# A change to a kernel

A Trainium2 kernel in raw Bass. Each change is traced through the code before it is run; then its result is given, and at the end why.

## The inputs

From the reference program:

~~~python
kernel_name = 'mk_metaformer_d4_conv_nhwc384_r4_c60a18'
~~~

The reference program's inputs, by name, type and shape:

~~~text
x: float32 [16, 16, 16, 96]
L0_conv_Wqkv: float32 [96, 288]
L0_conv_bqkv: float32 [288]
L0_conv_Wm: float32 [96, 96]
L0_conv_bm: float32 [96]
L0_conv_rel_table: float32 [49, 3]
L0_ffn_W1: float32 [384, 96]
L0_ffn_b1: float32 [384]
L0_ffn_W2: float32 [96, 384]
L0_ffn_b2: float32 [96]
L1_conv_w_qkv: float32 [96, 288]
L1_conv_w_out: float32 [96, 96]
L1_conv_b_out: float32 [96]
L1_ffn_gate_w: float32 [96, 4]
L1_ffn_gate_b: float32 [4]
L1_ffn_w1: float32 [4, 96, 384]
L1_ffn_b1: float32 [4, 384]
L1_ffn_w2: float32 [4, 384, 96]
L1_ffn_b2: float32 [4, 96]
L2_conv_w_pw1: float32 [96, 192]
L2_conv_star_scale: float32 [1]
L2_conv_star_bias: float32 [1]
L2_conv_w1: float32 [2, 8, 24, 24]
L2_conv_b1: float32 [2, 8, 24]
L2_conv_w2: float32 [2, 8, 24, 24]
L2_conv_b2: float32 [2, 8, 24]
L2_conv_w_pw2: float32 [192, 96]
L2_ffn_gate_w: float32 [96, 4]
L2_ffn_gate_b: float32 [4]
L2_ffn_w1: float32 [4, 96, 384]
L2_ffn_b1: float32 [4, 384]
L2_ffn_w2: float32 [4, 384, 96]
L2_ffn_b2: float32 [4, 96]
L3_conv_pwconv1_w: float32 [96, 192]
L3_conv_act1_scale: float32 [1]
L3_conv_act1_bias: float32 [1]
L3_conv_fc1_w: float32 [96, 24]
L3_conv_mlp_scale: float32 [1]
L3_conv_mlp_bias: float32 [1]
L3_conv_fc2_w: float32 [24, 768]
L3_conv_complex_weights: float32 [14, 8, 4, 2]
L3_conv_pwconv2_w: float32 [192, 96]
L3_ffn_gate_w: float32 [96, 4]
L3_ffn_gate_b: float32 [4]
L3_ffn_w1: float32 [4, 96, 384]
L3_ffn_b1: float32 [4, 384]
L3_ffn_w2: float32 [4, 384, 96]
L3_ffn_b2: float32 [4, 96]
~~~

## The kernel

This version passes the check below. Parts that the changes do not touch are left out, as marked.

~~~python
import numpy as np
import concourse.bass as bass
from concourse import mybir
from contextlib import ExitStack
F32 = mybir.dt.float32
F32R = mybir.dt.float32r
ALU = mybir.AluOpType
ACT = mybir.ActivationFunctionType
AX = mybir.AxisListType
P = 128
IMGS, HW, C = 16, 16, 96
TOK = IMGS * HW * HW
TILES = TOK // P
GT = 4
GROUPS = TILES // GT
GTOK = GT * P
HEADS, DH = 3, 32
QSCALE = DH ** -0.5
HID, EXP = 384, 4
# ... lines 20 to 36 left out
def program(nc, a, out):
    ctx = ExitStack()
    with ctx:
        def sb(name, shape, dt=F32):
            return ctx.enter_context(nc.sbuf_tensor(name, shape, dt))
        def sem(name):
            return ctx.enter_context(nc.semaphore(name))
        PS = ctx.enter_context(nc.psum_tensor("PS", [P, 8, 512], F32))
        def bank(i, n=512, rows=P):
            return PS[0:rows, i, 0:n]
        TB = bank(7, 512, C)
        GP = PS[:, 4, EXP * C:EXP * C + GT * 2 * EXP]
# ... lines 49 to 59 left out
        euler = sb("euler", [P, GT * EXP])
        XN = sb("XN", [P, GT, C])
        XH = [sb(f"XH{i}", [P, GTOK], F32R) for i in range(2)]
# ... lines 63 to 70 stand in the diff
        bm1 = sb("bm1", [P, 32])
        qT = sb("qT", [P, GTOK])
        V = sb("V", [P, GT, C])
        SC = sb("SC", [P, GT * HEADS * 64])
        mx = sb("mx", [P, HEADS * GT])
        PF = sb("PF", [P, HEADS, GT, P])
        PT = sb("PT", [P, HEADS, GTOK])
        sm = sb("sm", [P, HEADS * GT])
        rc = sb("rc", [P, HEADS * GT])
        OT = sb("OT", [C + 1, GTOK])
# ... lines 81 to 102 left out
        Y2 = sb("Y2", [P, FT, C])
        M1h = [sb(f"M1h{i}", [P, EXP * HID], F32R) for i in range(3)]
        M1l = [sb(f"M1l{i}", [P, EXP * HID], F32R) for i in range(3)]
# ... lines 106 to 111 stand in the diff
        GW = [sb(f"GW{i}", [P, 2 * EXP], F32R) for i in range(3)]
        gs = sb("gs", [P, GT, 2 * EXP])
        B2 = [sb(f"B2_{i}", [P, EXP, C]) for i in range(3)]
        GB = PF[:].rearrange("p h t j -> p (h t j)")[:, 0:GT * EXP * C].rearrange("p (t e c) -> p t e c", t=GT, e=EXP)
        H = [sb(f"H{i}", [P, CK, GTOK]) for i in range(2)]
# ... lines 117 to 136 left out
        BL, BK, BR = 8, 24, 32
# ... lines 138 to 140 left out
        hflat = [H[i][:, :, :].rearrange("p a b -> p (a b)") for i in range(2)]
        WID = (2 * P, MED)
        R, HH = ([hflat[0][:, o:o + GT * w].rearrange("p (t m) -> p t m", t=GT) for w in WID] for o in (0, 1024))
        XP = [hflat[0][:, o:o + 1152].rearrange("p (c i r n) -> p c i r n", c=2, i=2, r=2) for o in (2048, 3200)]
        O1 = hflat[0][:, 4352:4352 + 1152].rearrange("p (q n) -> p q n", q=4)
        Z = hflat[1][:, 4608:4608 + 1152].rearrange("p (c i r n) -> p c i r n", c=2, i=2, r=2)
        CL = hflat[1][:, 0:1152].rearrange("p (c n) -> p c n", c=2)
        ZX = hflat[1][:, 1152:2304].rearrange("p (c n) -> p c n", c=2)
        XF = [hflat[0][0:C, o:o + 1024].rearrange("p (c r i f) -> p c r i f", c=2, r=2, i=2) for o in (2048, 3200)]
        HA = hflat[0][:, 4352:4352 + GT * MED].rearrange("p (t m) -> p t m", t=GT)
        OF = [hflat[1][:, o:o + 1024].rearrange("p (c i n) -> p c i n", c=2, i=2) for o in (2304, 3840)]
        PF3 = hflat[1][:, 3456:3456 + 384].rearrange("p (i n) -> p i n", i=2)
        OU = hflat[1][:, 2304:2304 + 1152].rearrange("p (c i r n) -> p c i r n", c=2, i=2, r=2)
        PA = [hflat[1][:, o:o + GT * HEADS * 32] for o in (3072, 3456)]
        kT = hflat[0][:, 4608:4608 + HEADS * GTOK].rearrange("p (h t) -> p h t", h=HEADS)
        Y1 = [hflat[1][:, o:o + CH * FT * P].rearrange("p (c n) -> p c n", c=CH) for o in (0, CH * FT * P)]
        FX = hflat[1][:, 2 * CH * FT * P:2 * CH * FT * P + FT * C].rearrange("p (t c) -> p t c", t=FT)
# ... lines 158 to 164 stand in the diff
        YH = [hflat[0][:, o:o + CH * FT * P].rearrange("p (c n) -> p c n", c=CH) for o in (0, CH * FT * P)]
        cwx = sb("cwx", [112, 2 * NF])
        RB = sb("RB", [112, 3, 2 * HF])
# ... lines 168 to 181 left out
        RTm = sb("RTm", [C, 2, 4, NF])
        RT = [sb(f"RT{i}", [P, 4, C], F32R) for i in range(2)]
        MA = hflat[1][0:C, 0:1024].rearrange("p (q r n) -> p q r n", q=4, r=2)
# ... lines 185 to 191 stand in the diff
        xu = [sem(f"x_updated{i}") for i in range(8)]
        q_pe, k_pe, q_a, k_a, v_a, s_pe, sc_r, sc_a, mx_v, sub_v, exp_a = (
            sem(n) for n in ("q_pe", "k_pe", "q_a", "k_a", "v_a", "s_pe", "sc_r", "sc_a", "mx_v", "sub_v", "exp_a"))
        ptp_pe, pt_a, pt_v, tr_v, pv_pe, sum_v, rcp_v, nrm_v, ot_a, wo_pe = (
            sem(n) for n in ("ptp_pe", "pt_a", "pt_v", "tr_v", "pv_pe", "sum_v", "rcp_v", "nrm_v", "ot_a", "wo_pe"))
        ft_pe, fh_a, fl_v, fu_pe, y1_a, ab_v, gm1_v, gm2_v, g1_pe, g2_pe = (
            sem(n) for n in ("ft_pe", "fh_a", "fl_v", "fu_pe", "y1_a", "ab_v", "gm1_v", "gm2_v", "g1_pe", "g2_pe"))
        qs1_v, qs2_v, zero_p, y2_a = (sem(n) for n in ("qs1_v", "qs2_v", "zero_p", "y2_a"))
        fst_v, fag_p, fxn_p = (sem(n) for n in ("fst_v", "fag_p", "fxn_p"))
        cl_v, ge_a, fd_pe, y2_v = (sem(n) for n in ("cl_v", "ge_a", "fd_pe", "y2_v"))
        up_pe, gelu_a, dn_pe, gate_v, gexp_p, comb_v = (
            sem(n) for n in ("up_pe", "gelu_a", "dn_pe", "gate_v", "gexp_p", "comb_v"))
        part_v, row_d = sem("part_v"), sem("row_d")
        low_d = [sem(f"low_d{i}") for i in range(2)]
        h_pe, r_a, sq_a, h_v, dft_pe, xf_a, m1_pe, o1_a, m2_pe, z_a = (
            sem(n) for n in ("h_pe", "r_a", "sq_a", "h_v", "dft_pe", "xf_a", "m1_pe", "o1_a", "m2_pe", "z_a"))
        c_v, zx_p, o_v, fold_v, pp_pe, ps_a, id_pe = (sem(n) for n in ("c_v", "zx_p", "o_v", "fold_v", "pp_pe", "ps_a", "id_pe"))
        cw_pe, cw_a, w_pe, prod_v, y_p, pool_v, f1_pe, rt_a, rt_v, f2_pe, rt_pe, rt_x, le_a = (
            sem(n) for n in ("cw_pe", "cw_a", "w_pe", "prod_v", "y_p", "pool_v", "f1_pe", "rt_a", "rt_v", "f2_pe",
                             "rt_pe", "rt_x", "le_a"))
        cw_v, rt_h, sq2_a = sem("cw_v"), sem("rt_h"), sem("sq2_a")
        dc_a = sem("dc_a")
        stored, rt_m, gb_p, pad_v = (sem(n) for n in ("stored", "rt_m", "gb_p", "pad_v"))
# ... lines 215 to 236 left out
        def has(g, n, least=0, most=GROUPS - 1):
            return not isinstance(g, int) or least <= g + n <= most
        HALF = (slice(0, P // 2), slice(P // 2, P))
        def after(eng, s, value):
            if not (isinstance(value, int) and value <= 0):
                eng.wait_ge(s, value)
# ... lines 243 to 273 left out
        def _(sp):
            with nc.allow_non_contiguous_dma(reason="small weights"):
# ... lines 276 to 299 left out
                def stack(e, g):
                    p = g % 2
                    sp.wait_ge(lo_v, 8 * (2 + 2 * e) + g + 1)
                    for j in range(3):
                        if j > 0:
                            sp.dma_start(XS[p][j][0:C].bitcast(F32), XH[p][0:C, :].bitcast(F32)).then_inc(low_d[p], 16)
                        sp.dma_start(XS[p][j][C:P].bitcast(F32), XL[p][j * 32:j * 32 + 32, :].bitcast(F32)).then_inc(low_d[p], 16)
                expert_rows(0)
                for _ in range(1):
# ... lines 309 to 337 left out
                    for k in range(2):
                        for r in range(2):
                            for h in range(2):
                                rows = slice(64 * h + BR * k, 64 * h + BR * k + BK)
# ... lines 342 to 347 left out
                    for k in range(2):
                        for r in range(2):
                            for o in range(2):
                                rows, cols = (slice(64 * x + BR * k, 64 * x + BR * k + BK) for x in (r, o))
# ... lines 352 to 376 left out
            for g in range(GROUPS):
                sp.wait_ge(xu[7], g + 1)
# ... lines 379 to 382 left out
        def _(pool):
# ... lines 384 to 388 left out
            def normalise(m, eps, n, have, part, x, xn, turned, done):
                def rows(v):
# ... lines 391 to 403 left out
                pool.tensor_tensor(xn, x, rows(mean), ALU.subtract).then_inc(part, 1)
# ... lines 405 to 409 left out
                pool.tensor_tensor(xn, xn, rows(rs), ALU.mult).then_inc(done, 1)
# ... lines 411 to 418 left out
            def moe(phase, k, e):
                def body(g, p):
# ... lines 421 to 436 left out
                    if has(g, 0):
# ... lines 438 to 440 left out
                        pool.tensor_tensor(x, x, GB[:, :, 0, :], ALU.add).then_inc(xu[phase], 1)
# ... lines 442 to 485 left out
            mixer_walk(pool, mixer3, -1)
            moe(7, 6, 2)
        @block.scalar
# ... lines 489 to 500 stand in the diff
                act.dma_start(WM[1][C:C + 1, :], a["L1_conv_b_out"].rearrange("(a n) -> a n", a=1)).then_inc(watt, 16)
            def prep_hi(m, p, ups=None):
                act.wait_ge(tp_pe, m + 1)
                if ups is None:
                    after(act, xt_used, m - 1)
# ... lines 506 to 511 stand in the diff
                   .then_inc(fh_a, 1)
            def attention(phase, ka):
                bs = 32 if ka == 0 else 64
                def body(g, p):
# ... lines 516 to 521 stand in the diff
                            act.wait_ge(ptp_pe, 2 * g + u + 1)
                            act.activation(PTC[:, u * 6 * bs:(u + 1) * 6 * bs], bank(u, 6 * bs), ACT.Copy).then_inc(pt_a, 1)
# ... lines 524 to 529 stand in the diff
                        if ka == 1:
                            act.activation(OT[0:C, :].rearrange("c (r w q) -> c w r q", w=2, q=8),
                                           PS[0:C, 0:2, 0:GTOK // 2].rearrange("c w (r q) -> c w r q", q=8), ACT.Copy).then_inc(ot_a, 1)
# ... lines 533 to 554 stand in the diff
                        act.wait_ge(xt_used, m + 2)
                        act.activation(V[:].rearrange("p t c -> p (t c)"), bank(VW, GT * C), ACT.Copy).then_inc(v_a, 1)
                    if has(g, 3, 2, PREPS[phase]):
                        prep_hi(m + 3, 1 - p)
                attention_walk(act, body, ka)
            act.wait_ge(bias_v, 2)
            act.wait_ge(ms_v, 1)
            for h in range(HEADS):
                ins = act.activation(kT[C:P, h, :].rearrange("p (r j) -> p r j", j=32),
# ... lines 564 to 569 stand in the diff
                    c, u = j // 2, j % 2
                    act.wait_ge(fu_pe, 6 * q + j + 1)
                    after(act, ge_a, 3 * (q - 1))
                    act.activation(Y1[q % 2][:, c, u * 3 * P:(u + 1) * 3 * P], bank(j % 3, 3 * P), ACT.Identity,
                                   bias=b1c[:, c:c + 1]).then_inc(y1_a, 1)
            def ffn_out(q):
                act.wait_ge(fd_pe, 2 * q + 2)
                after(act, xu[1], q)
                act.activation(Y2[:].rearrange("p (u t) c -> p u (t c)", u=2), PS[:, 3:5, 0:3 * C], ACT.Copy).then_inc(y2_a, 1)
            ffn_y1(0)
            ffn_hi(1)
            for q in range(FG):
                if q + 1 < FG:
                    ffn_y1(q + 1)
                if q + 2 < FG:
# ... lines 585 to 590 stand in the diff
                    act.wait_ge(cl_v, 3 * q + c + 1)
                    after(act, fd_pe, 2 * (q - 1))
                    act.activation(YH[q % 2][:, c, :], Y1[q % 2][:, c, :], ACT.Gelu, scale=qs[:, 0:1]).then_inc(ge_a, 1)
            act.wait_ge(q_pe, 9)
            act.activation(qT[0:C, :], bank(0, 512, C), ACT.Copy, scale=QSCALE).then_inc(q_a, 1)
            act.wait_ge(k_pe, 9)
            act.activation(KT[0:C, :], bank(1, 512, C), ACT.Copy).then_inc(k_a, 1)
# ... lines 598 to 600 left out
            def moe(phase, k, e):
# ... lines 602 to 606 left out
                def body(g, p):
# ... lines 608 to 617 left out
                    if closing(g, phase) and phase == 5:
# ... lines 619 to 624 left out
                        mix_image(-1, 1, 0)
# ... lines 626 to 629 left out
            def mix_relu(kc, k, g):
# ... lines 631 to 634 left out
                for i in range(2):
                    if i == 1:
                        act.wait_ge(xt_used, 8 * k + g + 2)
                    ts = slice(2 * i, 2 * i + 2)
                    act.activation(R[kc][:, ts, :], bank(h_bank(kc, g, i), 2 * WID[kc]).rearrange("p (t m) -> p t m", t=2), ACT.Relu)\
                       .then_inc(r_a, 1)
            def mix_star(g, i):
                ts = slice(2 * i, 2 * i + 2)
                act.wait_ge(r_a, 2 * (8 + g + 1) + i + 1)
                act.activation(R[1][:, ts, :], R[1][:, ts, :], ACT.Square).then_inc(sq_a, 1)
# ... lines 645 to 648 left out
            def mix_square(g):
                for i in range(2):
                    ts = slice(2 * i, 2 * i + 2)
                    act.wait_ge(r_a, 2 * (g + 1) + i + 1)
                    act.activation(R[0][:, ts, :], R[0][:, ts, :], ACT.Square).then_inc(sq2_a, 1)
            def mix_spectrum(g, p):
                for n, j in enumerate(BY_IMAGE):
# ... lines 656 to 658 left out
                    act.activation(XP[1 - p][:, c, i, :, :], bank(dft_bank(g, j), 2 * FR).rearrange("p (r n) -> p r n", r=2), ACT.Copy,
                                   scale=SBc[0][:, 0:1]).then_inc(dc_a, 1)
# ... lines 661 to 663 left out
            def mix_image(g, p, i):
                act.wait_ge(dft_pe, 4 * (8 + g + 1) + 2 * i + 2)
                after(act, prod_v, 8 * g)
                act.activation(XF[1 - p][:, :, :, i, :], bank(dft3_bank(g, i), 512, C).rearrange("p (c r f) -> p c r f", c=2, r=2), ACT.Copy)\
                   .then_inc(xf_a, 2)
            def mix_out(kc, g):
# ... lines 670 to 672 left out
                act.activation(PF3, PS[:, PBK, 0:4 * C].rearrange("p (i n) -> p i n", i=2), ACT.Copy).then_inc(ps_a, 2)
# ... lines 674 to 695 left out
            def routing_relu(i, n=2):
                w = n // 2
                act.wait_ge(f1_pe, i + w)
                act.activation(hr[:, 0:n], TB[0:24, 0:n], ACT.Relu, scale=1.0 / (HW * HW)).then_inc(rt_a, w)
# ... lines 700 to 705 left out
            def routing_hi(i, p):
                act.wait_ge(rt_pe, i + 1)
                after(act, w_pe, 4 * (i - 1))
                for row in (0, 64):
                    ins = act.activation(RT[p][row:row + NF, :, :].rearrange("p q c -> p (q c)"),
                                         bank(route_bank(i), 4 * C, NF), ACT.Copy)
                ins.then_inc(rt_h, 1)
            def complex_weights():
                for j in range(4):
                    act.wait_ge(cw_pe, j + 1)
                    act.activation(CW[:, 2 * j * HF:2 * (j + 1) * HF], bank(CWB[j], 2 * HF, NF), ACT.Copy,
                                   scale=-1.0 if j == 3 else 1.0).then_inc(cw_a, 1)
# ... lines 718 to 720 left out
            def mixer3(g, p):
# ... lines 722 to 728 left out
                if has(g, -1):
                    mix_out(1, g - 1)
                if has(g, 1):
# ... lines 732 to 742 stand in the diff
        @block.vector
        def _(dve):
            for i in range(3):
                dve.memset(GBr[i][:, EXP:], 0.0)
# ... lines 747 to 752 stand in the diff
            dve.memset(onesf[:], 1.0).then_inc(ms_v, 1)
            def halves(hi, lo, src, count):
                dve.tensor_copy(hi, src).then_inc(split_v, 1)
                dve.wait_ge(split_v, count + 1)
                dve.tensor_tensor(lo, src, hi.bitcast(F32), ALU.subtract).then_inc(split_v, 1)
            def prep_stats(m, n, prev, this):
                if isinstance(n, int) and n >= GROUPS:
                    dve.wait_ge(this, n - GROUPS + 1)
                    n = n - GROUPS
                elif isinstance(prev, tuple):
# ... lines 763 to 765 left out
                after(dve, xn_p, m)
                for t in range(GT):
                    ins = dve.bn_stats(stats[:, t, :], xt(n, t))
# ... lines 769 to 774 stand in the diff
                    dve.tensor_reduce(pl[:, p, :], TB.rearrange("p (i n) -> p i n", i=2), AX.X, ALU.add).then_inc(pool_v, 1)
            def x6(q):
                return X[:, q * FT * C:(q + 1) * FT * C].rearrange("p (t c) -> p t c", t=FT)
# ... lines 778 to 782 left out
            def ffn_lo(q):
                dve.wait_ge(fh_a, q + 1)
                dve.tensor_tensor(FL[0:C, :].rearrange("p (u n) -> p u n", u=2), PS[0:C, FT_BANKS[min(q, 1)], 0:3 * P],
# ... lines 786 to 790 left out
            def attention(phase, ka, prev):
                bs = 32 if ka == 0 else 64
                scv = SC[:, 0:GT * HEADS * bs].rearrange("p (u j) -> p u j", j=bs)
                if ka == 0:
                    scu = SC[:, 0:GT * HEADS * bs].rearrange("p (a v j) -> p a v j", a=2, j=bs)
                    S = scores(0).rearrange("p u t h j -> p u (t h) j")
                    top = mx[:].rearrange("p (u v) -> p u v", u=2)
                else:
                    scu = SC[:, 0:GT * HEADS * bs].rearrange("p (t h j) -> p t h j", t=GT, j=bs)
                    S = scores(1)
                    top = mx[:].rearrange("p (t h) -> p t h", t=GT)
                upd = xu[phase]
                def body(g, p):
# ... lines 804 to 808 left out
                    if has(g, 1):
                        dve.wait_ge(s_pe, n + 2)
# ... lines 811 to 816 left out
                        dve.tensor_tensor(scu, S, top.unsqueeze(3).to_broadcast(list(S.shape)), ALU.subtract).then_inc(sub_v, 1)
# ... lines 818 to 820 left out
                    if has(g, 1):
# ... lines 822 to 826 left out
                        if ka == 1:
                            after(dve, ptp_pe, 2 * g + 2)
                            dve.tensor_tensor(PFC.rearrange("p (u j) -> p u j", j=bs), scv,
                                              rc[:].unsqueeze(2).to_broadcast([P, HEADS * GT, bs]), ALU.mult).then_inc(nrm_v, 1)
                        else:
# ... lines 832 to 835 left out
                            dve.transpose(PA[1 - p], SC[:, 0:GT * HEADS * bs]).then_inc(tr_v, 1)
                    if ka == 0 and isinstance(g, int):
# ... lines 838 to 841 left out
                        if g == 5:
                            weight_signs()
                            dve.wait_ge(xn_p, 8)
                            dve.wait_ge(xu[0], 2)
# ... lines 846 to 853 left out
                    if ka == 1 and isinstance(g, int) and g == GROUPS:
# ... lines 855 to 857 left out
            prep_stats(0, 0, (x_zero, 16), None)
            dve.wait_ge(w_bias, 48)
            for k in range(2):
                cols = slice(16 * k, 16 * k + 16)
                ins = dve.tensor_tensor(BI[C:P, :, cols], BI[C:P, :, cols], bm0[C:P, cols].unsqueeze(1).to_broadcast([P - C, HEADS, 16]), ALU.mult)
            ins.then_inc(bias_v, 1)
            dve.wait_ge(bias_v, 1)
            dve.tensor_tensor(BI[C:P], BI[C:P], bm1[C:P].unsqueeze(1).to_broadcast([P - C, HEADS, 32]), ALU.add).then_inc(bias_v, 1)
            dve.wait_ge(w_id, 16)
# ... lines 867 to 877 stand in the diff
            dve.tensor_copy(w1t[:], bank(1, HID, C)).then_inc(wt_v, 1)
            dve.wait_ge(wt_pe, 2)
            dve.tensor_copy(w2t[:], bank(2, CH * C).rearrange("p (c o) -> p c o", c=CH)).then_inc(wt_v, 1)
# ... lines 881 to 887 left out
            def weight_means():
                dve.wait_ge(wt_pe, 3)
                dve.tensor_scalar(gmean[:, 0:FG], bank(3, FG), 1.0 / (gs1 * C), None, ALU.mult)
                dve.tensor_scalar(gmean[:, 8:8 + FG], PS[:, 3, 16:16 + FG], 1.0 / (gs2 * HID), None, ALU.mult).then_inc(wt_v, 1)
            def weight_below():
                dve.wait_ge(wt_v, 5)
                for g in range(FG):
                    c1, c2 = slice(g * gs1, (g + 1) * gs1), slice(g * gs2, (g + 1) * gs2)
# ... lines 896 to 898 left out
            def weight_signs():
                dve.wait_ge(wt_v, 6)
                for g in range(FG):
                    c1, c2 = slice(g * gs1, (g + 1) * gs1), slice(g * gs2, (g + 1) * gs2)
# ... lines 903 to 906 left out
            def expert_weights(i):
# ... lines 908 to 910 left out
                halves(M1h[i][0:C], M1l[i][0:C], raw[0:C], EW[i])
# ... lines 912 to 933 left out
            def second_row(r):
                dve.wait_ge(g2_pe, 2 * r + 1)
                dve.tensor_reduce(gmx[:, 1:2], PS[0:1, 7, 256:256 + P], AX.X, ALU.max).then_inc(gm2_v, 1)
            def second_scale(r):
                dve.wait_ge(g2_pe, 2 * r + 2)
                dve.tensor_scalar(qe[:, 1:2], PS[:, 7, 384:385], QEPS, 1.0 / QB, ALU.add, ALU.mult).then_inc(qs2_v, 1)
# ... lines 940 to 945 left out
                dve.scalar_tensor_tensor(x6(r), Y2[:], qs[:, 1:2], x6(r), ALU.mult, ALU.add).then_inc(xu[1], 1)
            ffn_stats(2)
            for q in range(FG):
# ... lines 949 to 967 left out
                dve.tensor_reduce(gmx[:, 0:1], PS[0:1, 7, 0:P], AX.X, ALU.max).then_inc(gm1_v, 1)
# ... lines 969 to 976 left out
                dve.tensor_scalar(qe[:, 0:1], PS[:, 7, P:P + 1], QEPS, 1.0 / QB, ALU.add, ALU.mult).then_inc(qs1_v, 1)
# ... lines 978 to 991 left out
            def gating_head(b, m, b_layer):
                dve.wait_ge(xt_used, m + 1)
# ... lines 994 to 1088 left out
            def mix_x(kc, g, upd):
                dve.wait_ge(id_pe, 8 * kc + g + 1)
                dve.tensor_tensor(xg(g), xg(g), bank(IB[kc], GT * C), ALU.add).then_inc(upd, 1)
# ... lines 1092 to 1158 left out
            def mixer3(g, p):
# ... lines 1160 to 1173 left out
                if has(g, 3, 2, PREPS[6]):
                    prep_stats(m + 3, g + 3, xu[5], xu[6])
# ... lines 1176 to 1181 left out
                if prep:
                    prep_lo(m + 2, p, g + 2 if has(g, 2, 2) else None)
                if has(g, 0):
# ... lines 1185 to 1196 stand in the diff
            moe(7, 6, 2)
        @block.tensor
        def _(pe):
            def three(o, wh, wl, xh, xl):
# ... lines 1201 to 1213 stand in the diff
                if extra:
                    after(pe, *extra)
                for t in range(GT):
                    o = turned(m)[:, t * P:(t + 1) * P]
                    if windows:
                        o = o.rearrange("p (h r c) -> p r h c", h=2, r=8)
                    ins = pe.transpose(o, XN[:, t, :], ident[:])
                ins.then_inc(tp_pe, 1)
            def weight_turns():
                pe.wait_ge(wffn, 16 * 4)
                for c in range(CH):
                    ins = pe.transpose(PS[0:C, 1, c * P:(c + 1) * P], w1raw[:, c, :], ident[:])
                ins.then_inc(wt_pe, 1)
                for c in range(CH):
                    ins = pe.transpose(PS[:, 2, c * C:(c + 1) * C], w2raw[:, c * P:(c + 1) * P], ident[0:C, 0:C])
                ins.then_inc(wt_pe, 1)
            def weight_sums():
                pe.wait_ge(wt_v, 3)
                pe.matmul(PS[:, 3, 0:FG], onesf[0:C, :], gsum[0:C, 0:FG], start=True, stop=True)
                pe.matmul(PS[:, 3, 16:16 + FG], onesf[:], gsum2[:, 0:FG], start=True, stop=True).then_inc(wt_pe, 1)
            def ffn_turn(q):
                pe.wait_ge(fxn_p, q + 1)
                after(pe, fl_v, q)
                for t in range(FT):
                    ins = pe.transpose(PS[0:C, FT_BANKS[min(q, 1)].start + t // 3, (t % 3) * P:(t % 3 + 1) * P], FX[:, t, :], ident[:])
                ins.then_inc(ft_pe, 1)
            def ffn_up(q, j):
                c, u = j // 2, j % 2
                if j == 0:
                    pe.wait_ge(fl_v, q + 1)
                after(pe, y1_a, 6 * q + j - 2)
# ... lines 1245 to 1250 stand in the diff
                k = C + 1 if ka == 0 else C
                bs = 32 if ka == 0 else 64
                def body(g, p):
                    n, m = 8 * ka + g, 8 * ka + g
                    more = has(g, 1)
                    if ka == 0 and isinstance(g, int) and g == GROUPS - 1:
                        pe.wait_ge(q_a, GROUPS)
                        pe.wait_ge(k_a, GROUPS)
                        pe.wait_ge(ot_a, GROUPS - 1)
                        ffn_turn(0)
                    if more:
                        pe.wait_ge(q_a, n + 2)
                        pe.wait_ge(k_a, n + 2)
                        if has(g, 0):
                            pe.wait_ge(sub_v, n + 1)
                        if isinstance(g, int) and g == -1:
                            if ka == 0:
                                pe.wait_ge(bias_v, 3)
                                pe.wait_ge(bias_a, 1)
                        for t in range(GT):
                            for w in range(P // bs):
                                rows, ts = slice(w * bs, (w + 1) * bs), slice(t * P + w * bs, t * P + (w + 1) * bs)
                                if ka == 0:
                                    ins = pe.matmul(scores(0)[rows, t // 2, t % 2], qT[:, ts], kT[:, :, ts], start=True, stop=True)
                                else:
                                    for h in range(HEADS):
                                        hs = slice(h * DH, (h + 1) * DH)
                                        ins = pe.matmul(scores(1)[rows, t, h], qT[hs, ts], KT[hs, ts], start=True, stop=True)
                        ins.then_inc(s_pe, 1)
                    if has(g, 0):
                        pe.wait_ge(v_a, n + 1)
                        if ka == 1:
                            pe.wait_ge(nrm_v, n + 1)
                            after(pe, ot_a, n)
                            for u in range(2):
                                for v in range(2 * HEADS):
                                    for rows in HALF:
                                        o = (2 * HEADS * u + v) * bs
                                        ins = pe.matmul(PS[rows, u, v * bs:(v + 1) * bs], PFC[rows, o:o + bs], ident[rows, rows], start=True, stop=True)
# ... lines 1290 to 1292 left out
                    if has(g, -1):
                        if not has(g, 0):
                            pe.wait_ge(xu[phase], g - 1)
                        pe.wait_ge(ot_a, n)
                        for t in range(GT):
                            for rows in HALF:
# ... lines 1299 to 1304 stand in the diff
                        elif isinstance(g, int) and g == GROUPS - 1:
                            pe.wait_ge(fl_v, 1)
                        if not has(g, -1):
                            after(pe, ot_a, n)
                            if ka == 0:
                                pe.wait_ge(wt_v, 5)
                        for t in range(GT):
                            if ka == 1:
                                for w, keys in enumerate(HALF):
                                    for h in range(HEADS):
                                        rows = slice(h * DH, (h + 1) * DH)
                                        ins = pe.matmul(PS[rows, w, t * bs:(t + 1) * bs], V[keys, t, rows],
                                                        PTC[keys, (t * HEADS + h) * bs:(t * HEADS + h + 1) * bs], start=True, stop=True)
                            else:
                                for q in range(P // bs):
                                    keys = slice(q * bs, (q + 1) * bs)
                                    for h in range(HEADS):
                                        rows = slice(h * DH, (h + 1) * DH)
# ... lines 1323 to 1353 stand in the diff
                        pe.wait_ge(ot_a, GROUPS)
                        for j in range(6):
                            ffn_up(0, j)
                attention_walk(pe, body, ka)
            pe.wait_ge(w_id, 16)
            prep_turn(0)
# ... lines 1360 to 1362 left out
            pe.wait_ge(xu[0], GROUPS)
            def down(q, t):
# ... lines 1365 to 1367 left out
                for rows in HALF:
                    pe.matmul(PS[rows, 3 + t // 3, (t % 3) * C:(t % 3 + 1) * C], onesf[:, rows], b2bc[:], start=True, stop=False)
                for c in range(CH):
                    for rows in HALF:
                        ins = pe.matmul(PS[rows, 3 + t // 3, (t % 3) * C:(t % 3 + 1) * C],
                                        YH[q % 2][:, c, t * P + rows.start:t * P + rows.stop],
# ... lines 1374 to 1376 left out
            def second_max(r):
                pe.wait_ge(gm2_v, 2 * r + 1)
                pe.wait_ge(qs1_v, 2 * min(r + 2, FG) - 1)
                pe.transpose(PS[0:1, 7, 256:256 + P], am1[:, 1:2], ident[:]).then_inc(g2_pe, 1)
            def second_scale(r):
                pe.wait_ge(gm2_v, 2 * r + 2)
                pe.matmul(PS[:, 7, 384:385], onesf[0:1, :], gmx[:, 1:2], start=True, stop=True).then_inc(g2_pe, 1)
            def first_products():
                x = XH[0], XL[0]
                def weights(i):
# ... lines 1387 to 1398 stand in the diff
                if q == FG:
                    first_products()
                for t in range(FT):
                    if more:
# ... lines 1403 to 1408 left out
                    if t == 3:
# ... lines 1410 to 1413 left out
                        if q == FG - 1:
                            pe.wait_ge(fl_v, FG)
                            prep_turn(8, True)
                        if q < FG:
                            pe.wait_ge(gm1_v, 2 * q + 1)
                            after(pe, qs2_v, 2 * r + 1)
                            pe.transpose(PS[0:1, 7, 0:P], am1[:, 0:1], ident[:]).then_inc(g1_pe, 1)
                    if t == 5 and q < FG:
                        pe.wait_ge(gm1_v, 2 * q + 2)
                        pe.matmul(PS[:, 7, P:P + 1], onesf[0:1, :], gmx[:, 0:1], start=True, stop=True).then_inc(g1_pe, 1)
                    if output and t >= 3:
                        down(q - 1, t)
            prep_turn(9, True)
# ... lines 1427 to 1431 left out
            def moe(phase, k, e, busy):
                def up(b, p, lo, hi, turned=None):
                    for c in range(lo, hi):
                        if isinstance(b, int) and b == 8 * e:
                            if c == busy:
                                pe.wait_ge(xu[phase - 1], GROUPS)
                            if c == 5:
                                pe.wait_ge(lo_v, 8 * k + 2)
                        if c == 11 and turned is not None:
                            pe.wait_ge(lo_v, turned)
# ... lines 1442 to 1448 left out
                    for c in range(lo, hi):
                        rows, cs = slice(c % 3 * 32, c % 3 * 32 + 32), slice(c * P, (c + 1) * P)
                        pe.matmul(bank(UB[c]), M1h[e][rows, cs], XL[p][rows, :], start=False, stop=True).then_inc(up_pe, 1)
                def gate(b, p):
                    after(pe, gate_v, NGV * b - NGV + 1)
                    for t in range(GT):
                        ts, o = slice(t * P, (t + 1) * P), 2 * t * EXP
                        pe.matmul(GP[:, o:o + 2 * EXP], XH[p][0:C, ts], GW[e][0:C], start=True, stop=False)
                        ins = pe.matmul(GP[:, o:o + EXP], XL[p][0:C, ts], GW[e][0:C, 0:EXP], start=False, stop=True)
                    ins.then_inc(xt_used, 1)
                def down(b, g, p, t):
                    Y = bank(4 + t % 2, EXP * C)
                    if t == 0:
                        if isinstance(g, int) and g == 0:
                            pe.wait_ge(xu[phase - 1], GROUPS)
# ... lines 1464 to 1473 left out
                def body(g, p):
# ... lines 1475 to 1496 left out
                    if has(g, 1):
                        pe.wait_ge(lo_v, m + 2)
# ... lines 1499 to 1518 left out
            def mix_h(kc, k, g, p):
                m = 8 * k + g
                pe.wait_ge(lo_v, m + 2)
                for t in range(GT):
                    ts = slice(t * P, (t + 1) * P)
# ... lines 1524 to 1527 left out
                ins.then_inc(xt_used, 1)
# ... lines 1529 to 1566 left out
            def first_mlp(g, p):
                for c in range(2):
                    for r in range(2):
                        for h in range(2):
                            rows = slice(64 * h, 64 * h + 64)
# ... lines 1572 to 1640 left out
            def mixer3(g, p):
                def weights(order):
                    for n in order:
                        pe.matmul(bank(WB[n], 8 * HF, C), RT[p][:, BY_IMAGE[n], :], CWS[:], start=True, stop=True).then_inc(w_pe, 1)
# ... lines 1645 to 1650 left out
                if has(g, 0):
                    pe.wait_ge(rt_x, 2 if isinstance(g, int) and g == 0 else g + 1)
# ... lines 1653 to 1666 left out
                if has(g, -1):
                    if not has(g, 0):
                        pe.wait_ge(xu[6], g - 1)
# ... lines 1670 to 1740 left out
    both = np.stack([inv2, inv2 * np.array([1, -1])[:, None, None]], 0)
    k["k_idft"] = both.reshape(2, 2, P, P).transpose(2, 1, 0, 3).reshape(P, 4, P)
    return {n: np.ascontiguousarray(v, dtype=np.float32) for n, v in k.items()}
def bias_rows(table):
    c = np.stack(np.meshgrid(np.arange(4), np.arange(4), indexing="ij")).reshape(2, -1)
    d = (c[:, :, None] - c[:, None, :] + 3).transpose(1, 2, 0)
    rows = table[d[..., 0] * 7 + d[..., 1]].transpose(0, 2, 1)
# ... lines 1748 to 1761 left out
~~~

## The check

Each version is built for the chip and then run in the instruction-level simulator with its race detector on. The run must end, and the outputs must be finite and agree with the reference within bounds. A version can fail by a data race, a semaphore race, a deadlock, NaN or inf, wrong values, a read of memory that it has not written, or a refusal by the build. The simulator fills memory that was never written with NaN and refuses most reads of bytes that still belong to an earlier tile.

## Change 1, to the kernel above

~~~diff
--- before.py
+++ after.py
@@ -63,8 +63,9 @@
         XL = [sb(f"XL{i}", [P, GTOK], F32R) for i in range(2)]
         raw = sb("raw", [P, EXP * HID])
         onesf = sb("onesf", [P, P])
-        WAh = [sb(f"WAh{i}", [P, 3 * C], F32R) for i in range(2)]
-        WAl = [sb(f"WAl{i}", [P, 3 * C], F32R) for i in range(2)]
+        WAh = [sb(f"WAh{i}", [P, 2 * C], F32R) for i in range(2)]
+        WAl = [sb(f"WAl{i}", [P, 2 * C], F32R) for i in range(2)]
+        WV = [sb(f"WV{i}", [C + 1, C]) for i in range(2)]
         WM = [sb(f"WM{i}", [C + 1, C]) for i in range(2)]
         BI = sb("BI", [P, HEADS, 32])
         bm0 = sb("bm0", [P, 32])
@@ -106,6 +107,7 @@
         M2 = [sb(f"M2_{i}", [P, CK, C]) for i in range(3)]
         B1 = [sb(f"B1_{i}", [P, CK]) for i in range(3)]
         X4 = sb("X4", [P, GTOK], F32R)
+        xv0 = sb("xv0", [C + 1, GTOK])
         XS = [[XH[0][:], FHL[:, 0:GTOK], FHL[:, GTOK:2 * GTOK]], [XH[1][:], FHL[:, 2 * GTOK:3 * GTOK], X4[:]]]
         GWr = [sb(f"GWr{i}", [P, EXP]) for i in range(3)]
         GBr = [sb(f"GBr{i}", [P, 2 * EXP]) for i in range(3)]
@@ -158,7 +160,8 @@
         FT_BANKS = (slice(0, 2), slice(5, 7))
         def turned(m):
             return bank(5 if isinstance(m, int) and m in (8, 9) else 7, 512, C)
-        KB, QB1, VW = (4, 5), 4, 6
+        XV = [xv0[:], hflat[0][:, 2304:2304 + GTOK]]
+        QB01, KB, VW = (5, 4), (4, 5), 6
         KT = hflat[0][:, 4608:4608 + GTOK]
         PFC = PF[:].rearrange("p h t j -> p (h t j)")[:, 0:GT * HEADS * 64]
         PTC = PT[:].rearrange("p h t -> p (h t)")[:, 0:GT * HEADS * 64]
@@ -185,7 +188,7 @@
         MB = hflat[1][0:C, 1152:2176].rearrange("p (q r n) -> p q r n", q=4, r=2)
         xin, x_first, watt, wffn, wmoe, wfft = (sem(n) for n in ("xin", "x_first", "watt", "wffn", "wmoe", "wfft"))
         ms_p, ms_v, split_v = (sem(n) for n in ("ms_p", "ms_v", "split_v"))
-        w_id, w_qkv, w_bias, x_zero, bias_v, bias_a = (sem(n) for n in ("w_id", "w_qkv", "w_bias", "x_zero", "bias_v", "bias_a"))
+        w_id, w_qkv, w_bias, x_zero, bias_v, bias_a, xv_a = (sem(n) for n in ("w_id", "w_qkv", "w_bias", "x_zero", "bias_v", "bias_a", "xv_a"))
         wt_pe, wt_v, wm_s = sem("wt_pe"), sem("wt_v"), sem("wm_s")
         st_v, ag_p, xn_p = (sem(n) for n in ("st_v", "ag_p", "xn_p"))
         tp_pe, hi_a, lo_v, xt_used = (sem(n) for n in ("tp_pe", "hi_a", "lo_v", "xt_used"))
@@ -489,12 +492,15 @@
         def _(act):
             with nc.allow_non_contiguous_dma(reason="small weights"):
                 act.dma_start(ident[:], a["k_ident"]).then_inc(w_id, 16)
-                act.dma_start(raw[0:C, 0:3 * C], a["L0_conv_Wqkv"]).then_inc(w_qkv, 16)
-                act.dma_start(raw[C:C + 1, 0:3 * C], a["L0_conv_bqkv"].rearrange("(a n) -> a n", a=1)).then_inc(w_qkv, 16)
+                act.dma_start(raw[0:C, 0:2 * C], a["L0_conv_Wqkv"][:, 0:2 * C]).then_inc(w_qkv, 16)
+                act.dma_start(raw[C:C + 1, 0:2 * C], a["L0_conv_bqkv"].rearrange("(a n) -> a n", a=1)[:, 0:2 * C]).then_inc(w_qkv, 16)
                 act.dma_start(BI[C:P], a["L0_conv_rel_table"]).then_inc(w_bias, 16)
                 act.dma_start(bm0[C:P], a["k_bm0"]).then_inc(w_bias, 16)
                 act.dma_start(bm1[C:P], a["k_bm1"]).then_inc(w_bias, 16)
-                act.dma_start(raw[0:C, 3 * C:6 * C], a["L1_conv_w_qkv"]).then_inc(watt, 16)
+                act.dma_start(raw[0:C, 2 * C:4 * C], a["L1_conv_w_qkv"][:, 0:2 * C]).then_inc(watt, 16)
+                act.dma_start(WV[0][0:C, :], a["L0_conv_Wqkv"][:, 2 * C:3 * C]).then_inc(watt, 16)
+                act.dma_start(WV[0][C:C + 1, :], a["L0_conv_bqkv"].rearrange("(a n) -> a n", a=1)[:, 2 * C:3 * C]).then_inc(watt, 16)
+                act.dma_start(WV[1][0:C, :], a["L1_conv_w_qkv"][:, 2 * C:3 * C]).then_inc(watt, 16)
                 act.dma_start(WM[0][0:C, :], a["L0_conv_Wm"]).then_inc(watt, 16)
                 act.dma_start(WM[0][C:C + 1, :], a["L0_conv_bm"].rearrange("(a n) -> a n", a=1)).then_inc(watt, 16)
                 act.dma_start(WM[1][0:C, :], a["L1_conv_w_out"]).then_inc(watt, 16)
@@ -506,6 +512,9 @@
                 else:
                     act.wait_ge(up_pe, ups)
                 act.activation(XH[p][0:C, :], turned(m), ACT.Copy).then_inc(hi_a, 1)
+            def whole(m, p):
+                after(act, xt_used, m - 1)
+                act.activation(XV[p][0:C, :], turned(m), ACT.Copy).then_inc(xv_a, 1)
             def ffn_hi(q):
                 act.wait_ge(ft_pe, q + 1)
                 act.activation(FH[0:C, :].rearrange("p (u n) -> p u n", u=2), PS[0:C, FT_BANKS[min(q, 1)], 0:3 * P], ACT.Copy)\
@@ -516,6 +525,9 @@
                     n, m = 8 * ka + g, 8 * ka + g
                     if ka == 0 and isinstance(g, int) and g == GROUPS - 1:
                         ffn_hi(0)
+                    if has(g, 2, 1):
+                        act.wait_ge(lo_v, m + 3)
+                        whole(m + 2, p)
                     if has(g, 0) and ka == 1:
                         after(act, pv_pe, n)
                         for u in range(2):
@@ -524,6 +536,23 @@
                     if has(g, 1):
                         act.wait_ge(sub_v, n + 2)
                         act.activation(SC[:, 0:GT * HEADS * bs], SC[:, 0:GT * HEADS * bs], ACT.Exp).then_inc(exp_a, 1)
+                    def copy_keys():
+                        after(act, s_pe, n + 2)
+                        if ka == 1:
+                            act.wait_ge(q_pe, n + 3)
+                            act.activation(qT[0:C, :], bank(QB01[1], 512, C), ACT.Copy, scale=QSCALE).then_inc(q_a, 1)
+                        act.wait_ge(k_pe, n + 3)
+                        if ka == 1:
+                            act.activation(KT[0:C, :], bank(KB[1], 512, C), ACT.Copy).then_inc(k_a, 1)
+                        else:
+                            for h in range(HEADS):
+                                rows = slice(h * DH, (h + 1) * DH)
+                                ins = act.activation(kT[rows, h, :], PS[rows, KB[0], :], ACT.Copy)
+                            ins.then_inc(k_a, 1)
+                            act.wait_ge(q_pe, n + 3)
+                            act.activation(qT[0:C, :], bank(QB01[0], 512, C), ACT.Copy, scale=QSCALE).then_inc(q_a, 1)
+                    if ka == 0 and has(g, 2):
+                        copy_keys()
                     if has(g, 0):
                         act.wait_ge(pv_pe, n + 1)
                         after(act, wo_pe, n)
@@ -533,22 +562,8 @@
                         else:
                             act.activation(OT[0:C, :].rearrange("c (t q j) -> c q t j", t=GT, q=4),
                                            PS[0:C, 0:4, 0:GTOK // 4].rearrange("c q (t j) -> c q t j", t=GT), ACT.Copy).then_inc(ot_a, 1)
-                    if has(g, 2) and not (ka == 1 and isinstance(g, int) and g == -2):
-                        after(act, s_pe, n + 2)
-                        if ka == 1:
-                            act.wait_ge(q_pe, n + 3)
-                            act.activation(qT[0:C, :], bank(QB1, 512, C), ACT.Copy, scale=QSCALE).then_inc(q_a, 1)
-                        act.wait_ge(k_pe, n + 3)
-                        if ka == 1:
-                            act.activation(KT[0:C, :], bank(KB[1], 512, C), ACT.Copy).then_inc(k_a, 1)
-                        else:
-                            for h in range(HEADS):
-                                rows = slice(h * DH, (h + 1) * DH)
-                                ins = act.activation(kT[rows, h, :], PS[rows, KB[0], :], ACT.Copy)
-                            ins.then_inc(k_a, 1)
-                        if ka == 0:
-                            act.wait_ge(q_pe, n + 3)
-                            act.activation(qT[0:C, :], bank(0, 512, C), ACT.Copy, scale=QSCALE).then_inc(q_a, 1)
+                    if ka == 1 and has(g, 2) and g > -2:
+                        copy_keys()
                     if ka == 0 and isinstance(g, int) and g == -2:
                         prep_hi(1, 1)
                     if has(g, 1):
@@ -564,6 +579,8 @@
                                      BI[C:P, h, :].unsqueeze(1).to_broadcast([P - C, GTOK // 32, 32]), ACT.Copy)
             ins.then_inc(bias_a, 1)
             prep_hi(0, 0)
+            act.wait_ge(lo_v, 1)
+            whole(0, 0)
             attention(0, 0)
             def ffn_y1(q):
                 for j in range(6):
@@ -585,6 +602,7 @@
                     ffn_hi(q + 2)
                 if q == FG - 1:
                     prep_hi(8, 0)
+                    whole(8, 0)
                 if q > 0:
                     ffn_out(q - 1)
                 for c in range(CH):
@@ -732,11 +750,10 @@
                     mix_star(g, 1)
                 if has(g, 1, 2):
                     routing_hi(g + 1, 1 - p)
-                if has(g, 1):
-                    mix_image(g, p, 0)
                 if has(g, 2, 2):
                     routing_relu(g + 2)
                 if has(g, 1):
+                    mix_image(g, p, 0)
                     mix_image(g, p, 1)
             mixer_walk(act, mixer3, 0)
             moe(7, 6, 2)
@@ -747,6 +764,7 @@
             dve.memset(kT[0:C], 0.0)
             for i in range(2):
                 dve.memset(XH[i][C:C + 1, :].bitcast(F32), 1.0)
+                dve.memset(XV[i][C:C + 1, :], 1.0)
             dve.memset(OT[C:C + 1, :], 1.0)
             dve.memset(qc[:, 0:1], QCLIP)
             dve.memset(qc[:, 1:2], -QCLIP)
@@ -769,6 +787,8 @@
                 ins.then_inc(st_v, 1)
             def prep_lo(m, p, pool=None):
                 dve.wait_ge(hi_a, m + 1)
+                if isinstance(m, int) and m == 8:
+                    dve.wait_ge(xv_a, 9)
                 dve.tensor_tensor(XL[p][0:C, :], turned(m), XH[p][0:C, :].bitcast(F32), ALU.subtract).then_inc(lo_v, 1)
                 if pool is not None:
                     after(dve, f1_pe, pool - 1)
@@ -867,11 +887,11 @@
             dve.tensor_copy(qT[C:P, :].rearrange("p (r j) -> p r j", j=32),
                             ident[C:P, C:P].unsqueeze(1).to_broadcast([P - C, GTOK // 32, 32])).then_inc(bias_v, 1)
             dve.wait_ge(w_qkv, 32)
-            halves(WAh[0][0:C + 1], WAl[0][0:C + 1], raw[0:C + 1, 0:3 * C], 0)
+            halves(WAh[0][0:C + 1], WAl[0][0:C + 1], raw[0:C + 1, 0:2 * C], 0)
             prep_stats(1, 1, (x_first, 16), None)
             prep_lo(0, 0)
-            dve.wait_ge(watt, 16 * 5)
-            halves(WAh[1][0:C], WAl[1][0:C], raw[0:C, 3 * C:6 * C], 2)
+            dve.wait_ge(watt, 16 * 8)
+            halves(WAh[1][0:C], WAl[1][0:C], raw[0:C, 2 * C:4 * C], 2)
             gs1, gs2 = HID // FG, C // FG
             s2 = sg2[:].rearrange("p (c o) -> p c o", c=CH)
             dve.wait_ge(wt_pe, 1)
@@ -1185,12 +1205,12 @@
                     products((2, 3))
                 if has(g, 1):
                     mix_halves(1, g, 1)
-                if has(g, -1):
-                    mix_x(1, g - 1, xu[6])
                 if has(g, 1, 2):
                     routing_out(g + 1, 1 - p)
                 if has(g, 2, 2):
                     routing_star(g + 2)
+                if has(g, -1):
+                    mix_x(1, g - 1, xu[6])
                 if isinstance(g, int) and g == 0:
                     zero_rows(1, OF)
             mixer_walk(dve, mixer3, 0)
@@ -1201,13 +1221,12 @@
                 pe.matmul(o, wh, xh, start=True, stop=False)
                 pe.matmul(o, wh, xl, start=False, stop=False)
                 return pe.matmul(o, wl, xh, start=False, stop=True)
-            def terms(o, w, x, k, moving):
+            def terms(o, w, x, k):
                 wh, wl = w
                 xh, xl = x
-                for a, b, rows, first, last in ((wh, xh, k, True, False), (wh, xl, C, False, False), (wl, xh, k, False, True)):
-                    ins = pe.matmul(o, a[0:rows], b[0:rows], start=first, stop=last) if moving else \
-                        pe.matmul(o, b[0:rows], a[0:rows], start=first, stop=last)
-                return ins
+                pe.matmul(o, wh[0:k], xh[0:k], start=True, stop=False)
+                pe.matmul(o, wh[0:C], xl[0:C], start=False, stop=False)
+                return pe.matmul(o, wl[0:k], xh[0:k], start=False, stop=True)
             def prep_turn(m, windows=False, extra=None):
                 pe.wait_ge(xn_p, m + 1)
                 after(pe, lo_v, m)
@@ -1245,6 +1264,12 @@
                 w, us = W1B[0:C, c * P:(c + 1) * P], slice(u * 3 * P, (u + 1) * 3 * P)
                 pe.matmul(bank(j % 3, 3 * P), w, FH[0:C, us], start=True, stop=False)
                 pe.matmul(bank(j % 3, 3 * P), w, FL[0:C, us], start=False, stop=True).then_inc(fu_pe, 1)
+            def values(ka, x, k):
+                for t in range(GT):
+                    for rows in HALF:
+                        ins = pe.matmul(PS[rows, VW, t * C:(t + 1) * C], x[0:k, t * P + rows.start:t * P + rows.stop], WV[ka][0:k, :],
+                                        start=True, stop=True)
+                ins.then_inc(xt_used, 1)
             def attention(phase, ka):
                 def weights(i):
                     return WAh[ka][:, i * C:(i + 1) * C], WAl[ka][:, i * C:(i + 1) * C]
@@ -1299,6 +1324,19 @@
                                 ins = pe.matmul(PS[rows, 6, t * C:(t + 1) * C], OT[:, t * P + rows.start:t * P + rows.stop],
                                                 WM[ka][:], start=True, stop=True)
                         ins.then_inc(wo_pe, 1)
+                    def keys_of():
+                        x = XH[p], XL[p]
+                        pe.wait_ge(lo_v, m + 3)
+                        if ka == 0:
+                            terms(bank(KB[0], 512, C), weights(1), x, k).then_inc(k_pe, 1)
+                        if more:
+                            pe.wait_ge(sub_v, n + 2)
+                        terms(bank(QB01[ka], 512, C), weights(0), x, k).then_inc(q_pe, 1)
+                        if ka == 1:
+                            pe.wait_ge(xv_a, m + 3)
+                            terms(bank(KB[1], 512, C), weights(1), x, k).then_inc(k_pe, 1)
+                    if ka == 0 and has(g, 2):
+                        keys_of()
                     if has(g, 0):
                         if ka == 1:
                             pe.wait_ge(pt_a, 2 * g + 2)
@@ -1323,31 +1361,21 @@
                                         ins = pe.matmul(PS[rows, q, t * bs:(t + 1) * bs], V[keys, t, rows],
                                                         PA[p][keys, (t * HEADS + h) * bs:(t * HEADS + h + 1) * bs], start=True, stop=True)
                         ins.then_inc(pv_pe, 1)
-                    if has(g, 2) and not (ka == 1 and isinstance(g, int) and g == -2):
-                        x = XH[p], XL[p]
-                        pe.wait_ge(lo_v, m + 3)
-                        if ka == 1:
-                            pe.wait_ge(sub_v, n + 2)
-                            terms(bank(QB1, 512, C), weights(0), x, k, True).then_inc(q_pe, 1)
-                        terms(bank(KB[ka], 512, C), weights(1), x, k, True).then_inc(k_pe, 1)
-                        if ka == 0:
-                            if has(g, 0):
-                                pe.wait_ge(ot_a, n + 1)
-                            terms(bank(0, 512, C), weights(0), x, k, True).then_inc(q_pe, 1)
+                    if ka == 1 and has(g, 2) and g > -2:
+                        keys_of()
                     if ka == 0 and isinstance(g, int) and g == -2:
                         weight_turns()
-                        prep_turn(1)
+                        prep_turn(1, extra=(xv_a, 1))
                     if more and not (ka == 1 and isinstance(g, int) and g == -1):
-                        xh, xl = XH[1 - p], XL[1 - p]
                         if has(g, -1):
                             pe.wait_ge(xu[phase], g)
-                        for t in range(GT):
-                            ts = slice(t * P, (t + 1) * P)
-                            ins = terms(PS[:, VW, t * C:(t + 1) * C], weights(2), (xh[:, ts], xl[:, ts]), k, False)
-                        ins.then_inc(xt_used, 1)
+                        elif ka == 0:
+                            pe.wait_ge(watt, 16 * 8)
+                        values(ka, XV[1 - p], k)
                     if ka == 0 and isinstance(g, int) and g == -1:
                         weight_sums()
                     if has(g, 3, 2, PREPS[phase]):
+                        pe.wait_ge(xv_a, min(m + 3, 16) if isinstance(m, int) else m + 3)
                         prep_turn(m + 3, ka == 1 and has(g, 3))
                     if ka == 0 and isinstance(g, int) and g == GROUPS - 1:
                         pe.wait_ge(wt_v, 7)
@@ -1387,12 +1415,9 @@
                     return WAh[1][:, i * C:(i + 1) * C], WAl[1][:, i * C:(i + 1) * C]
                 pe.wait_ge(lo_v, 9)
                 pe.wait_ge(y1_a, 6 * FG)
-                terms(bank(0, 512, C), weights(0), x, C, True).then_inc(q_pe, 1)
-                terms(bank(1, 512, C), weights(1), x, C, True).then_inc(k_pe, 1)
-                for t in range(GT):
-                    ts = slice(t * P, (t + 1) * P)
-                    ins = terms(PS[:, VW, t * C:(t + 1) * C], weights(2), (XH[0][:, ts], XL[0][:, ts]), C, False)
-                ins.then_inc(xt_used, 1)
+                terms(bank(0, 512, C), weights(0), x, C).then_inc(q_pe, 1)
+                terms(bank(1, 512, C), weights(1), x, C).then_inc(k_pe, 1)
+                values(1, XV[0], C)
             ffn_turn(1)
             for q in range(FG + 1):
                 r, more, output = q - 2, q + 1 < FG, 0 < q
~~~

### Trace

1. The hunks, in the diff's order.
 - `WAh`/`WAl` shrink to `2*C` columns. New `WV[0..1]` is [97, 96] fp32 and new `xv0` is [97, 512] fp32.
 - `XV = [xv0, hflat[0][:, 2304:2816]]`. `QB01 = (5, 4)` moves the layer 0 q projection from bank 0 to bank 5.
 - New semaphore `xv_a`.
 - DMAs: `raw` takes columns 0:2C and 2C:4C, `WV` is loaded, and `watt` grows to 8 transfers.
 - ACT: `whole`, `copy_keys` (earlier for ka 0), `whole(0,0)`, `whole(8,0)`. In mixer3, `routing_relu` moves ahead of `mix_image(.,0)`.
 - DVE: memset of XV's ones row, a wait on `xv_a` at m = 8, `watt` 128. In mixer3, `mix_x` moves after `routing_out` and `routing_star`.
 - PE: `terms` simplified, `values`, `keys_of`, and `xv_a` waits before turns.

2. Space. `WA*` gives back 4 × 384 = 1536 bytes. `WV` takes 2 × 384 = 768 and `xv0` takes 2048. Growth is 1280 bytes per partition, which is small. The total cannot be formed from the printed lines.

3. `watt` count. The transfers are `raw` L1, `WV[0]` twice, `WV[1]`, `WM[0]` twice and `WM[1]` twice. That is 8, or 128, matching both waits. PE waits 128 at g = -1 before the first `values(0, ...)`. Layer 1 reads `WV[1][0:96]`, covered by the same wait. With k = 97, `WV[0]` has rows 0:96 and row 96 loaded. Every byte has a writer.

4. Is the `values` operand form legal? It is an fp32 stationary [97, 64], an fp32 moving [97, 96], and an output of 64 partitions starting at 0 or 64. Column 4 × 96 = 384 fits bank 6. Each matmul is its own start/stop group, so the zero-region clearing in the Trainium skill's PSUM page harms nothing: no partial sum is open in that bank. No weights(2) slice remains in the printed code.

5. Is the ones row live? DVE writes `XV[i][96:97]` ahead of its first `lo_v` increment. PE waits `lo_v` 1 before any `values`. FFN's `YH[1]` later overwrites `XV[1]` row 96, but layer 1 uses k = 96 and never reads it.

6. `whole(m)` counts. `whole(0)` gives 1, and bodies g = -1..5 give m = 1..7, count 8. `whole(8)` gives 9, and layer 1 bodies give 9..15, count 16.
 - Overwriting `XV[p]` waits `xt_used >= m-1`, and `values(m-2)` is increment number m-1. The buffer is free.
 - At m = 8 ACT copies with no `lo_v` wait, but DVE waits `xv_a` 9 before reading the bank. The two readers do not meet in one bank.
 - Elsewhere ACT waits `lo_v` m+3 before `whole(m+2)`, after DVE's read.

7. Does `values(m+1)` see its XV? PE body g waits `q_a` n+2, incremented by `copy_keys` in ACT body g-1, and `whole(m+1)` stands before it in that body. At g = 6, `q_a` 8 follows `whole(7)`. For g = -1, `prep_turn(1, extra=(xv_a, 1))` covers `XV[0]`. For `first_products`, `lo_v` 9 carries `xv_a` 9. Closed.

8. Turn reuse of bank 7. `prep_turn(m+3)` waits `xv_a` m+3, which is `whole(m+2)`. At ka 1, g = 6, it would want 17, and `min` holds it at 16. Group 9 sits in bank 5, and layer 1 writes k into bank 5 only after `xv_a` m+3 = 10.

9. `XV[1]` overlaps `YH[1]` (2304:4608). `whole(9)` waits `lo_v` 10, which needs `prep_turn(9)`, issued on PE after the last `down`. Matmuls complete in order per the Trainium skill's TensorE page. `XV[1]` is clear of `KT` and `kT`, both from 4608.

10. Layer 0 q in bank 5. `scores` is not printed. The wait `sub_v` n+2 lets DVE finish scores g+1 first, and the next scores wait `q_a` n+2. At g = -2 no scores exist. The removed `ot_a` n+1 wait guarded bank 0. pv(g+1) into banks 0-3 still follows `pe.wait_ge(ot_a, n)` of its own body. `weight_turns` uses banks 1 and 2, released by `wt_v` 5.

11. Can the earlier keys block? First trip: `k_pe` 1 and `q_pe` 1 follow `lo_v` 1, then ACT copies. At g = -1: scores, `lo_v` 2, k, `sub_v` 1, q. ACT runs `whole(1)`, then exp after `sub_v` 1, then copies. Middle trip g = 3: ACT starts on `lo_v` 6, group 5. Its turn and `prep_hi` ran in body 2. DVE's `prep_lo` placement is among lines left out. If it stands before DVE's exp-dependent work, nothing cycles, and no printed line contradicts that. Last: g = 6 has no keys.

12. `XH` reuse. `xt_used` now comes from `values`, which does not read XH. `values(m+1)` is issued after `keys_of` of group m+1 one body earlier, so the count still implies XH is free.

13. `if ka == 1 and has(g, 2) and g > -2` drops the isinstance guard. For an integer walk it equals the old test. Whether `attention_walk` passes a symbolic g is left out.

14. Mixer3 reorder. `routing_relu` needs `f1_pe`, and `routing_star` benefits from the earlier relu. Question: did PE rely on `rt_x` to know that `mix_x(g-2)` had drained bank `IB[1]`? In the old order, `mix_x` of body g-1 preceded `routing_out(g)`, so waiting `rt_x` g+1 implied it. In the new order it does not. At g = 8 an explicit `xu[6]` wait of g-1 stands. For g = 1..7 the remaining order would come from body g's `prod_v` or halves semaphores, whose DVE increments come after `mix_x(g-2)`. The PE lines between are left out, so this stays possible, not shown.

15. Forecast: the printed counts for XV, `watt`, banks 4 to 7 and XH all close. The riskiest new access is `whole` sharing the turned bank, closed by `lo_v` m+3, `xv_a` 9 and the turn waits. The leftover risk is a PSUM race on `IB[1]` in mixer3, with the unguarded comparison behind it. A pass is the more likely result.

Verdict before the run: it passes the check (chance of passing: 70 in 100).

### Result

The version passed the check. It also gave the right result on a Trainium2 chip.

## Why change 1 passed

A near version failed with a data race:

~~~text
PsumBankConflict: PSUM bank conflict (core 0): PE WRITE(PS) and the earlier Activation READ(PS) both use PSUM bank 5, partitions 0-31, and nothing orders them: the earlier instruction is Activation instruction #150 and engine PE is only synchronized with Activation instructions through #149.
Prior Instruction I-2450 : ACT Activation wait:S[xt_used]>=8 out=[dt.float32@H0_set+2304:[[6144, 96], [1, 512]]] in=[dt.float32@PS_set+2560:[[4096, 96], [1, 512]], 0, 1, 0] func=ActivationFunctionType.Copy  update:S[xv_a]++1
[cut]
~~~

From that version to this one:

~~~diff
--- before.py
+++ after.py
@@ -1334,4 +1334,5 @@
                         terms(bank(QB01[ka], 512, C), weights(0), x, k).then_inc(q_pe, 1)
                         if ka == 1:
+                            pe.wait_ge(xv_a, m + 3)
                             terms(bank(KB[1], 512, C), weights(1), x, k).then_inc(k_pe, 1)
                     if ka == 0 and has(g, 2):
~~~

The tight place is PSUM bank 5 at the start of layer 1. `turned(m)` puts group 9 in bank 5, and `KB = (4, 5)` puts the layer 1 key projection there too. The change adds a third reader of the turned bank, `whole`.

In body g = -1, m is 7. ACT waits `lo_v` 10, then `whole(9)` copies bank 5 into `XV[1]` and brings `xv_a` to 10. PE's `keys_of` also waits `lo_v` 10 and then writes the keys to bank 5. `lo_v` shows only that `prep_hi` and DVE's subtraction have finished, so it releases both engines together; PE's further wait on `sub_v` 9, before the query projection, is on a DVE increment and says nothing of `whole(9)`. `pe.wait_ge(xv_a, m + 3)` is 10 here, exactly the increment of `whole(9)`.

The near version lacks only that line. Its message names an ACT Copy with `S[xt_used]>=8` (m - 1 with m = 9), reading `PS_set+2560` (5 × 512, bank 5), writing `H0_set+2304` and incrementing `xv_a`. PE was synchronized only through Activation instruction #149, one short of #150. The PE instruction is cut from the message, so `terms(bank(KB[1], 512, C), ...)` is the likely writer. The rule that engines may not meet in one bank and quadrant comes from the message and from the Trainium skill's PSUM page.

The trace in hindsight. The forecast was right. Step 8 decided it: "layer 1 writes k into bank 5 only after xv_a m+3 = 10".

Step 15 is false in saying the shared turned bank is "closed by `lo_v` m+3, `xv_a` 9 and the turn waits". For bank 5 those do not suffice, as the near version's run shows; `xv_a` 10 before the key projection closes it.

Step 14 is false in "For g = 1..7": `mix_x(g-2)` exists only from g = 2, so the range is 2..7.

Steps 10, 11, 13 and 14 rested in part on left-out lines (`scores`, `prep_lo` placement, `attention_walk`, PE's mixer3). The pass settles for the checker that no cycle, refused comparison or `IB[1]` race arose. The correct result on the chip stands beside it.

To carry over. When a change adds a reader of a PSUM bank on another engine, find every later writer of that bank, including those using it under another name such as `KB[1]`, and check that each is ordered after the new reader has finished (by the reader's own semaphore, or by one that carries it, as `lo_v` 9 carries `xv_a` 9) rather than only after what released the reader.
